# A change to a kernel

A Trainium2 kernel in Tile for eight cores. Each change is traced through the code before it is run; then its result is given, and at the end why.

## The inputs

From the reference program:

~~~python
kernel_name = 'mk_conv_attn_hybrid_d2_conv_nhwc1024_r4_ac42e3'
~~~

The reference program's inputs, by name, type and shape, before any split over the cores:

~~~text
x: bfloat16 [16, 16, 16, 256]
L0_conv_t: bfloat16 [16]
L0_conv_weights1: bfloat16 [16, 16, 16, 2]
L0_conv_ke_weights: bfloat16 [4, 8, 32]
L0_conv_ke_bias: bfloat16 [1, 1, 32]
L1_attn_W_q: bfloat16 [256, 256]
L1_attn_W_k: bfloat16 [256, 256]
L1_attn_W_v: bfloat16 [256, 256]
L1_attn_W_o: bfloat16 [256, 256]
L1_ffn_router_w: bfloat16 [256, 8]
L1_ffn_w_fc: bfloat16 [8, 256, 1024]
L1_ffn_w_proj: bfloat16 [8, 1024, 256]
~~~

## The kernel

This version passes the check below. Parts that the changes do not touch are left out, as marked.

~~~python
import math
import ml_dtypes
import numpy as np
import concourse.bass as bass
import concourse.tile as tile
from concourse import mybir
W = 96
F32 = mybir.dt.float32
BF16 = mybir.dt.bfloat16
ALU = mybir.AluOpType
AF = mybir.ActivationFunctionType
AX = mybir.AxisListType
NEG = -1.0e30
def input_shard_spec():
    return {"x": (("core_a", "core_b", "hbm"), None, None, None)}
def _consts():
    P = 128
    l = np.arange(256)
    m = np.arange(16)
    ang = 2 * np.pi * np.outer(l, m) / 256.0
    F = np.concatenate([np.cos(ang), -np.sin(ang)], axis=1)
    sc = np.where(m == 0, 1.0, 2.0) / 256.0
    Gr = (np.cos(ang) * sc).T
    Gi = (-np.sin(ang) * sc).T
    Gi[0] = 0.0
    G = np.concatenate([Gr, Gi], axis=0)
    q = np.arange(P)
# ... lines 28 to 38 stand in the diff
    gm = (q[:, None] // 8 == q[None, :] // 8) / 8.0
    half = 16
    fr = np.exp(np.float32(-math.log(10000.0)) * np.arange(half, dtype=np.float32) / np.float32(half)).astype(np.float32)
    ct = np.zeros((32, 3))
    ct[:, 0] = np.concatenate([fr, fr])
    ct[:, 1] = np.concatenate([np.zeros(16), np.full(16, 0.25)])
    ct[:, 2] = np.concatenate([np.zeros(16), np.full(16, np.pi / 2)])
    em = np.zeros((P, 16))
    k = np.arange(32)
# ... lines 48 to 54 stand in the diff
    P = 128
    can, cbn, cfn, ctn = _consts()
    ca_d = nc.inline_tensor(can, name="cst_a")
    cb_d = nc.inline_tensor(cbn, name="cst_b")
    cf_d = nc.inline_tensor(cfn, name="cst_f")
    ct_d = nc.inline_tensor(ctn, name="cst_t")
    out = outs[0]
    PE = mybir.EngineType.PE
    from contextlib import ExitStack, nullcontext
    with ExitStack() as st:
        cp = st.enter_context(tc.sbuf_pool(name="cp", bufs=1))
        wp = st.enter_context(tc.sbuf_pool(name="wp", bufs=1))
        sp = st.enter_context(tc.sbuf_pool(name="sp", bufs=2))
        ps = st.enter_context(tc.psum_pool(name="ps", bufs=2))
        pz = st.enter_context(tc.psum_pool(name="pz", bufs=1))
        def psum(tag, shape, dt, name):
            return (ps if tag in "abh" else pz).tile(shape, dt, name=name, tag=tag)
        x = []
        xv = ins["x"].rearrange("b t i c -> (b t i) c").rearrange("(n p) c -> p n c", p=P)
        def load(eng, shape, dt, src, name, pool=cp):
# ... lines 75 to 81 stand in the diff
        w8 = cp.tile([P, 16, 16, 2], BF16, name="w8")
        nc.sync.dma_start(out=w8[:].rearrange("p o x r -> p (o x r)"),
                          in_=ins["L0_conv_weights1"].rearrange("i o x r -> i (o x r)").partition_broadcast(8))
        cf = load(nc.sync, [P, cfn.shape[1]], F32, cf_d[:, :], "cf")
        keb = load(nc.sync, [32, 32], BF16, ins["L0_conv_ke_weights"].rearrange("h c m -> (h c) m"), "keb")
        kbb = load(nc.sync, [P, 32], BF16,
                   ins["L0_conv_ke_bias"].rearrange("a b m -> (a b m)").partition_broadcast(P), "kbb")
        Wqk = {}
        for nm in ("o", "q", "k", "v"):
# ... lines 91 to 115 stand in the diff
        WBA = cp.tile([P, 16, 4, 16], BF16, name="WBA")
        ab8 = cp.tile([P, 16, 16], BF16, name="ab8")
        awb = cp.tile([P, 2, 16], BF16, name="awb")
        rn = cp.tile([P, 16, 2], F32, name="rn")
        def timestep():
            v = nc.vector
            a_ = cp.tile([32, 16], F32, name="a_")
            u_ = cp.tile([32, 16], F32, name="u_")
            r_ = cp.tile([32, 16], F32, name="r_")
            v.tensor_scalar(a_[:], tb[:], freq, None, ALU.mult)
            yield
            v.tensor_scalar(u_[:], a_[:], 1.0 / (2 * math.pi), ph4, ALU.mult, ALU.add)
            yield
            MAGIC = 12582912.0
            v.tensor_scalar(u_[:], u_[:], MAGIC, None, ALU.add)
            yield
            v.tensor_scalar(u_[:], u_[:], MAGIC, None, ALU.subtract)
            yield
            C1 = 6.28125
            C2 = float(np.float32(np.round((2 * math.pi - C1) * 2**21) / 2**21))
            C3 = 2 * math.pi - C1 - C2
            src = a_
            for c in (C1, C2, C3):
                v.scalar_tensor_tensor(r_[:], u_[:], -c, src[:], ALU.mult, ALU.add)
                src = r_
                yield
            v.tensor_scalar(r_[:], r_[:], phs, 3.1415925, ALU.add, ALU.min)
            yield
            v.tensor_scalar(r_[:], r_[:], -3.1415925, None, ALU.max)
            nc.scalar.activation(E[:], r_[:], AF.Sin)
        kef = cp.tile([32, 32], F32, name="kef")
        def conv_weights():
# ... lines 148 to 154 stand in the diff
            return pt
        def conv_weights2(pt):
            nc.vector.tensor_tensor(wt[:].rearrange("p h x r -> p h (x r)"), pt[:],
                                    kbb[:].unsqueeze(1).to_broadcast([P, 2, 32]), ALU.add)
        w8r = w8[:].rearrange("p o x r -> p (x r) o")
        def expand(t):
            if t == 1:
                nc.scalar.activation(WBD[:, :, t, :], w8r, AF.Copy, scale=tm[:, t:t + 1])
            else:
                nc.vector.tensor_scalar(WBD[:, :, t, :], w8r, tm[:, t:t + 1], None, ALU.mult)
        a8 = cp.tile([P, 16, 16], F32, name="a8")
        sq8 = cp.tile([P, 16, 16, 2], F32, name="sq8")
        def abs_weights():
            nc.scalar.activation(sq8[:], w8[:], AF.Square)
        def abs_weights2():
            nc.gpsimd.tensor_tensor(a8[:], sq8[:, :, :, 0], sq8[:, :, :, 1], ALU.add)
        def expand_abs():
            for t in range(4):
                nc.vector.tensor_scalar(WBA[:, :, t, :], ab8[:], tm[:, t:t + 1], None, ALU.mult)
        def conv_norm():
            sq = cp.tile([P, 2, 16, 2], F32, name="sq")
            nc.vector.tensor_tensor(sq[:], wt[:], wt[:], ALU.mult)
            aw = cp.tile([P, 2, 16], F32, name="aw")
            nc.vector.tensor_tensor(aw[:], sq[:, :, :, 0], sq[:, :, :, 1], ALU.add)
# ... lines 179 to 185 stand in the diff
                    nc.tensor.matmul(pn[r, xx, :], WBA[r, xx].rearrange("p t o -> p (t o)"), awb[r, :, xx],
                                     start=True, stop=True)
            nc.vector.tensor_scalar(rn[:], pn[:], 1e-12, 1.0, ALU.add, ALU.max)
            nc.vector.reciprocal(rn[:], rn[:])
        WoT = cp.tile([P, 2, 256], BF16, name="WoT")
        A = cp.tile([P, 2, 256], BF16, name="A")
# ... lines 192 to 201 stand in the diff
        def router_b(pR):
            for k in range(2):
                nc.vector.scalar_tensor_tensor(Rc[:, k, :], pR[:], -1.0 / 256, Rf[:, k, :], ALU.mult, ALU.add)
# ... lines 205 to 236 stand in the diff
                    for ek in range(2):
                        nc.tensor.matmul(pBR[:, dk, :], Wqk["v"][:, ek, dk * 128:(dk + 1) * 128], WRhl[:, h, ek, :],
                                         start=(i == 0), stop=(i == 3))
                        i += 1
            nc.vector.tensor_copy(B[:, :, 256:264], pBR[:])
        def weight_products0():
            pw = psum("h", [P, 2, 256], BF16, "pw")
            for ek in range(2):
                for dk in range(2):
                    nc.tensor.transpose(pw[:, dk, ek * 128:(ek + 1) * 128], Wqk["o"][:, ek, dk * 128:(dk + 1) * 128], ident)
            nc.scalar.copy(WoT[:], pw[:])
        def weight_products1():
            pA = psum("h", [P, 2, 256], F32, "pA")
            for dk in range(2):
                for ek in range(2):
                    nc.tensor.matmul(pA[:, dk, :], Wqk["q"][:, ek, dk * 128:(dk + 1) * 128], Wqk["k"][:, ek, :],
                                     start=(ek == 0), stop=(ek == 1))
            nc.scalar.activation(A[:], pA[:], AF.Copy, scale=1.0 / 16)
        def weight_products2():
            pB = psum("h", [P, 2, 256], F32, "pB")
            for dk in range(2):
                for ek in range(2):
# ... lines 259 to 377 stand in the diff
            bs = sp.tile([P, 2, 6], F32, name="bs2")
            for n in range(2):
                nc.vector.bn_stats(bs[:, n, :], src[n])
            for n in range(2):
# ... lines 382 to 388 stand in the diff
            nc.vector.scalar_tensor_tensor(nmr[:], mv[:, 1, 0:1], -1.0, rs[:, 1:2], ALU.mult, ALU.mult)
            nc.vector.tensor_scalar(dst[:, 0, :], src[0], mv[:, 0, 0:1], rs[:, 0:1], ALU.subtract, ALU.mult)
            nc.scalar.activation(dst[:, 1, :], src[1], AF.Identity, bias=nmr[:], scale=rs[:, 1:2])
        T2s, lgs, Ms = {}, {}, {}
# ... lines 393 to 399 stand in the diff
            xn = cp.tile([P, 2, 256], BF16, name=f"xn{b}")
            rs1 = cp.tile([P, 2], F32, name=f"rs1{b}")
            src = [t[:] for t in pc]
            mv = ln_stats(src, rs1, f"1{b}")
            yield
            ln_apply(src, xn, mv, rs1, f"1{b}")
            T1 = cp.tile([P, 2, 256], F32, name=f"T1{b}")
            for n in range(2):
# ... lines 408 to 414 stand in the diff
                for k in range(2):
# ... lines 416 to 423 stand in the diff
            for dk in range(2):
                for k in range(2):
                    nc.tensor.matmul(pu[dk][:], A[:, k, dk * 128:(dk + 1) * 128], xnT[:, k, :],
                                     start=(k == 0), stop=(k == 1))
            nc.scalar.copy(uT[:, 0, :], pu[0][:])
            nc.vector.tensor_copy(uT[:, 1, :], pu[1][:])
            yield
            def values(n):
                pv = psum(tg, [P, 264], F32, "pv")
                for k in range(2):
# ... lines 434 to 441 stand in the diff
                for k in range(2):
                    nc.tensor.matmul(pS[qt][:, :kv], uT[:, k, qt * 128:(qt + 1) * 128],
                                     xnT[:, k, :kv], start=False, stop=(k == 1))
            values(1)
            yield
            T2 = cp.tile([P, 2, 256], F32, name=f"T2{b}")
            lg = cp.tile([P, 2, 8], F32, name=f"lg{b}")
            nmx, pr, sm, rsm, prT, pO = {}, {}, {}, {}, {}, {}
            for qt in (1, 0):
                kv = 128 * (qt + 1)
                nmx[qt] = sp.tile([P, 1], F32, name="nmx")
                nc.vector.tensor_reduce(nmx[qt][:], pS[qt][:, :kv], AX.X, ALU.max, negate=True)
                pr[qt] = sp.tile([P, 256], BF16, name="pr")
                sm[qt] = sp.tile([P, 1], F32, name="sm")
                exps[b] = nc.scalar.activation(pr[qt][:, :kv], pS[qt][:, :kv], AF.Exp, bias=nmx[qt][:],
                                               accum_out=sm[qt][:])
            yield
            for qt in (1, 0):
                kv = 128 * (qt + 1)
                rsm[qt] = sp.tile([P, 1], F32, name="rsm")
                nc.vector.reciprocal(rsm[qt][:], sm[qt][:])
                pT = psum(tg, [P, 256], BF16, "pT")
                for kt in range(qt + 1):
                    nc.tensor.transpose(pT[:, kt * 128:(kt + 1) * 128], pr[qt][:, kt * 128:(kt + 1) * 128], ident)
                prT[qt] = sp.tile([P, 256], BF16, name="prT")
# ... lines 467 to 477 stand in the diff
        exps, tls, Cs, wss = {}, {}, {}, {}
        def route_stage(b):
            tg = "ab"[b]
            T2, lg = T2s[b], lgs[b]
            top = cp.tile([P, 2, 8], F32, name=f"top{b}")
            tix = cp.tile([P, 2, 8], mybir.dt.uint32, name=f"tix{b}")
            for n in (1, 0):
                nc.vector.max(top[:, n, :], lg[:, n, :])
            xn2 = cp.tile([P, 2, 256], BF16, name=f"xn2{b}")
            rs2 = cp.tile([P, 2], F32, name=f"rs2{b}")
            src = [T2[:, 0, :], T2[:, 1, :]]
            mv = ln_stats(src, rs2, f"2{b}")
            for n in (1, 0):
                nc.vector.max_index(tix[:, n, :], top[:, n, :], lg[:, n, :])
            OH = cp.tile([P, 2, 2, 8], F32, name=f"OH{b}")
            nc.vector.tensor_tensor(OH[:], e8.unsqueeze(1).unsqueeze(1).to_broadcast([P, 2, 2, 8]),
                                    tix[:, :, 0:2].unsqueeze(3).to_broadcast([P, 2, 2, 8]), ALU.is_equal)
            M = cp.tile([P, 2, 8], BF16, name=f"M{b}")
            nc.vector.tensor_tensor(M[:], OH[:, :, 0, :], OH[:, :, 1, :], ALU.add)
            pp = psum(tg, [P, 2, 8], F32, "pp")
            nc.tensor.matmul(pp[:].rearrange("p a b -> p (a b)"), tri, M[:].rearrange("p a b -> p (a b)"),
                             start=True, stop=False, skip_group_check=True)
            nc.tensor.matmul(pp[:, 1, :], ones, M[:, 0, :], start=False, stop=True, skip_group_check=True)
            P1 = cp.tile([P, 2, 8], F32, name=f"P1{b}")
            nc.vector.scalar_tensor_tensor(P1[:], pp[:], 1.0, M[:], ALU.add, ALU.mult)
            Pm = cp.tile([P, 2, 8, W], BF16, name=f"Pm{b}")
            def onehot(e0, e1):
                for n in range(2):
                    nc.vector.tensor_tensor(Pm[:, n, e0:e1], iota1.unsqueeze(1).to_broadcast([P, e1 - e0, W]),
                                            P1[:, n, e0:e1].unsqueeze(2).to_broadcast([P, e1 - e0, W]), ALU.is_equal)
            onehot(0, 2)
            ln_apply(src, xn2, mv, rs2, f"2{b}")
            Ms[b] = (xn2, Pm)
            yield
            dl = cp.tile([P, 2], F32, name=f"dl{b}")
            nc.vector.tensor_tensor(dl[:], top[:, :, 0], top[:, :, 1], ALU.subtract)
            nc.vector.tensor_tensor(dl[:], dl[:], rs2[:], ALU.mult)
            th = cp.tile([P, 2], F32, name=f"th{b}")
            nc.scalar.activation(th[:], dl[:], AF.Tanh, scale=0.5)
            cw = cp.tile([P, 2, 2], F32, name=f"cw{b}")
            nc.vector.tensor_scalar(cw[:, :, 0], th[:], 0.5, 0.5, ALU.mult, ALU.add)
            nc.vector.tensor_scalar(cw[:, :, 1], th[:], -0.5, 0.5, ALU.mult, ALU.add)
            nc.vector.tensor_tensor(OH[:], OH[:], cw[:].unsqueeze(3).to_broadcast([P, 2, 2, 8]), ALU.mult)
            Cb = cp.tile([P, 2, 8], BF16, name=f"C{b}")
            nc.vector.tensor_tensor(Cb[:], OH[:, :, 0, :], OH[:, :, 1, :], ALU.add)
            for e in range(2, 8, 2):
                onehot(e, e + 2)
            Cs[b] = Cb
        def slot_weights(b):
            xn2, Pm = Ms[b]
            pws = psum("g", [W, 8], F32, "pws")
            for e in range(8):
                for n in range(2):
                    nc.tensor.matmul(pws[:, e:e + 1], Pm[:, n, e, :], Cs[b][:, n, e:e + 1], start=(n == 0), stop=(n == 1))
            ws = cp.tile([W, 8], F32, name=f"ws{b}")
            nc.vector.tensor_copy(ws[:], pws[:])
            wss[b] = ws
        xes, PTs, hTs, yTs, accs = {}, {}, {}, {}, {}
        def gather(s):
            b, e = divmod(s, 8)
            xn2, Pm = Ms[b]
            pg = psum("g", [P, 2, 2 * W], F32, "pgt")
            for k in range(2):
                for n in range(2):
                    nc.tensor.matmul(pg[:, k, :], xn2[:, n, k * 128:(k + 1) * 128],
                                     Pm[:, n, e:e + 2, :].rearrange("p e w -> p (e w)"), start=(n == 0), stop=(n == 1))
            xe = sp.tile([P, 2, 2 * W], BF16, name="xe")
            nc.vector.tensor_copy(xe[:], pg[:])
            for i in range(2):
                xes[s + i] = xe[:, :, i * W:(i + 1) * W]
        def weights_t(s):
            b, e = divmod(s, 8)
            Pm = Ms[b][1]
            ptr = psum("ab"[s // 8], [W, 2, 2, 128], BF16, "ptr")
            for i in range(2):
                for n in range(2):
                    nc.tensor.transpose(ptr[:, i, n, :], Pm[:, n, e + i, :], ident)
            PT = sp.tile([W, 2, 2, 128], BF16, name="PT")
# ... lines 556 to 558 left out
        def fc(s, hb):
            e = s % 8
            if hb == 0:
                hTs[s] = sp.tile([P, 8, W], BF16, name="hT")
            ph = psum("h", [P, 4, W], F32, "ph")
            for f4 in range(4):
                f = hb * 4 + f4
                for k in range(2):
                    nc.tensor.matmul(ph[:, f4, :], wfc[e][:, k, f * 128:(f + 1) * 128], xes[s][:, k, :],
                                     start=(k == 0), stop=(k == 1))
            with nullcontext():
                nc.scalar.activation(hTs[s][:, hb * 4:hb * 4 + 4, :], ph[:], AF.Gelu)
        def proj(s):
            e = s % 8
            py = psum("a", [P, 2, W], F32, "py")
            for dd in range(2):
                for f in range(8):
                    nc.tensor.matmul(py[:, dd, :], wpj[e][:, f, dd * 128:(dd + 1) * 128], hTs[s][:, f, :],
                                     start=(f == 0), stop=(f == 7))
            yT = sp.tile([P, 2, W], BF16, name="yT")
            nc.vector.tensor_copy(yT[:], py[:])
            yTs[s] = yT
        def proj_direct(s):
            e = s % 8
            py = psum("a", [W, 256], F32, "pyd")
            for f in range(8):
                nc.tensor.matmul(py[:], hTs[s][:, f, :], wpj[e][:, f, :], start=(f == 0), stop=(f == 7))
            y = sp.tile([W, 256], BF16, name="y")
            nc.vector.tensor_scalar(y[:], py[:], wss[s // 8][:, e:e + 1], None, ALU.mult)
            yTs[s] = y
        def yback(s):
            pyt = psum("ab"[s // 8], [W, 256], BF16, "pyt")
            for dd in range(2):
                nc.tensor.transpose(pyt[:, dd * 128:(dd + 1) * 128], yTs[s][:, dd, :], ident)
            y = sp.tile([W, 256], BF16, name="y")
            nc.vector.tensor_scalar(y[:], pyt[:], wss[s // 8][:, s % 8:s % 8 + 1], None, ALU.mult)
            yTs[s] = y
        def scatter(s):
            b, e = divmod(s, 8)
            if e == 0:
                accs[b] = psum("acc", [P, 2, 256], F32, "acc")
            acc = accs[b]
            for n in range(2):
                nc.tensor.matmul(acc[:, n, :], PTs[s][:, n, :], yTs[s][:], start=(e == 0 and n == 0), stop=(e == 7),
                                 skip_group_check=True)
        def send(b):
            acc, T2 = accs[b], T2s[b]
            mine = cp.tile([P, 2, 256], BF16, name=f"mine{b}")
            for n in range(2):
                nc.vector.tensor_tensor(mine[:, n, :], acc[:, n, :], T2[:, n, :], ALU.add)
            ev = cp.tile([P, 8, 2, 256], BF16, name=f"every{b}")
            with tc.collective(replica_groups=[list(range(8))], shared_outs=[ev[:]], sems=1) as cc:
                (recv,) = cc.sems
                cc.remote_dma_broadcast_einops(ev[:], mine[:], remote_sem=recv, repeat="R p n f -> S p R n f")
                cc.wait_inc(recv, 16, acquire=[ev[:]])
            of = out.rearrange("b t i c -> (b t i) c").rearrange("(r b n p) c -> b p r n c", r=8, b=2, p=P)
            for r in range(8):
                (nc.sync if r % 2 == 0 else nc.scalar).dma_start(out=of[b][:, r], in_=ev[:, r])
        def step(s):
            if s < 16:
                fc(s, 0)
                fc(s, 1)
            if s % 2 == 1 and s + 1 < 16:
                gather(s + 1)
            if 2 <= s < 18:
                if s - 2 < 15:
                    yback(s - 2)
            if s % 2 == 0 and s < 16:
                weights_t(s)
            if 1 <= s < 17:
                (proj if s - 1 < 15 else proj_direct)(s - 1)
            if 2 <= s < 18:
                scatter(s - 2)
        V_, S_, G_ = mybir.EngineType.DVE, mybir.EngineType.Activation, mybir.EngineType.Pool
        with tc.manual_schedule(engines={PE, V_, S_, G_}):
# ... lines 634 to 646 stand in the diff
            nc.gpsimd.tensor_copy(kef[:], keb[:])
            nc.gpsimd.tensor_copy(Rf[:], Rb[:])
            nc.scalar.preload_act_table(AF.Sqrt)
            pt = [None]
# ... lines 651 to 709 stand in the diff
        with tc.manual_schedule(engines={PE}):
            for s in range(10):
                if s == 7:
                    slot_weights(1)
                step(s)
        send(0)
        with tc.manual_schedule(engines={PE}):
            for s in range(10, 18):
                step(s)
        send(1)
~~~

## The check

Each version is built for the chip and then run in the instruction-level simulator with its race detector on. The run must end, and the outputs must be finite and agree with the reference within bounds. A version can fail by a data race, a semaphore race, a deadlock, NaN or inf, wrong values, a read of memory that it has not written, or a refusal by the build. The simulator fills memory that was never written with NaN and refuses most reads of bytes that still belong to an earlier tile. Tile gives a tile its slot at its first write; tiles of one tag take their slots in the order in which the code first writes them, while other ready work may be reordered; a deadlock over slots is found when the kernel is built.

## Change 1, to the kernel above

~~~diff
--- before.py
+++ after.py
@@ -28,11 +28,12 @@
     cmask = np.concatenate([np.zeros((P, P)), np.where(q[None, :] <= q[:, None], 0.0, NEG)], axis=1)
     tri = (q[:, None] < q[None, :]).astype(np.float64)
     Fp = F.reshape(2, P, 32).transpose(1, 0, 2).reshape(P, 64)
-    Gz = np.zeros((P, 2, 256))
-    for n in range(2):
-        Gz[32 * n:32 * n + 32, n] = G
-    GT = Gz[:64].reshape(64, 2, 2, P).transpose(3, 2, 1, 0).reshape(P, 256)
-    Gz = Gz.reshape(P, 512)
+    Gz = np.zeros((P, 4, 256))
+    for g in range(4):
+        Gz[32 * g:32 * g + 32, g] = G
+    GT = np.tile(G.reshape(32, 2, P).transpose(2, 1, 0), (1, 1, 4)).reshape(P, 256)
+    gb = (q[:, None] // 32 == np.arange(4)[None, :])
+    Gz = Gz.reshape(P, 1024)
     io = np.tile(np.arange(1, W + 1)[None, :], (P, 1))
     ca = np.concatenate([np.eye(P), Fp], axis=1).astype(ml_dtypes.bfloat16)
     cb = np.concatenate([Gz, cmask, tri, np.ones((P, P)), GT, io], axis=1).astype(ml_dtypes.bfloat16)
@@ -48,7 +49,7 @@
     em[:32] = (k[:, None] // 8 == np.arange(16)[None, :] % 4)
     tm = ((q[:, None] // 16) % 4 == np.arange(4)[None, :])
     e8 = np.tile(np.arange(8)[None, :], (P, 1))
-    cf = np.concatenate([gm, em, tm, e8], axis=1).astype(np.float32)
+    cf = np.concatenate([gm, em, tm, e8, gb], axis=1).astype(np.float32)
     return ca, cb, cf, ct.astype(np.float32)
 def kernel(tc, ins, outs):
     nc = tc.nc
@@ -75,7 +76,8 @@
             t = pool.tile(shape, dt, name=name)
             eng.dma_start(out=t[:], in_=src)
             return t
-        x.append(load(nc.sync, [P, 2, 256], BF16, xv[:, 0:2, :], "x0"))
+        xa = load(nc.sync, [P, 2, 2, 256], BF16, xv.rearrange("p (b n) c -> p b n c", b=2), "xa")
+        x = [xa[:, 0], xa[:, 1]]
         ca = load(nc.sync, [P, can.shape[1]], BF16, ca_d[:, :], "ca")
         tb = load(nc.sync, [32, 16], BF16, ins["L0_conv_t"][:].partition_broadcast(32), "tb")
         ct = load(nc.sync, [32, 3], F32, ct_d[:, :], "ct")
@@ -91,25 +93,25 @@
             Wqk[nm] = load(nc.gpsimd, [P, 2, 256], BF16, ins["L1_attn_W_" + nm].rearrange("(k p) d -> p k d", p=P), "W" + nm)
         Rb = load(nc.sync, [P, 2, 8], BF16, ins["L1_ffn_router_w"].rearrange("(k p) e -> p k e", p=P), "Rb")
         cb = load(nc.sync, [P, cbn.shape[1]], BF16, cb_d[:, :], "cb")
-        x.append(load(nc.sync, [P, 2, 256], BF16, xv[:, 2:4, :], "x1"))
         wfc, wpj = [], []
         for e in range(8):
             wfc.append(load(nc.sync, [P, 2, 1024], BF16, ins["L1_ffn_w_fc"][e].rearrange("(k p) f -> p k f", p=P), f"wfc{e}", wp))
             wpj.append(load(nc.sync, [P, 8, 256], BF16, ins["L1_ffn_w_proj"][e].rearrange("(k p) d -> p k d", p=P), f"wpj{e}", wp))
         ident = ca[:, 0:128]
         Fm = ca[:, 128:192].rearrange("p (k m) -> p k m", k=2)
-        Gz = cb[0:64, 0:512].rearrange("p (n l) -> p n l", n=2)
-        cmask = cb[:, 512:768]
-        tri = cb[:, 768:896]
-        ones = cb[:, 896:1024]
-        GT = cb[:, 1024:1280].rearrange("p (k n m) -> p k n m", k=2, n=2)
-        iota1 = cb[:, 1280:1280 + W]
+        Gz = cb[:, 0:1024].rearrange("p (g l) -> p g l", g=4)
+        cmask = cb[:, 1024:1280]
+        tri = cb[:, 1280:1408]
+        ones = cb[:, 1408:1536]
+        GT = cb[:, 1536:1792].rearrange("p (k m) -> p k m", k=2)
+        iota1 = cb[:, 1792:1792 + W]
         gm = cf[:, 0:128]
         em = cf[0:32, 128:144]
         tm = cf[:, 144:148]
         e8 = cf[:, 148:156]
+        gb = cf[:, 156:160]
         freq, ph4, phs = ct[:, 0:1], ct[:, 1:2], ct[:, 2:3]
-        mh = cp.tile([P, 2], F32, name="mh")
+        mh = cp.tile([P, 4], F32, name="mh")
         E = cp.tile([32, 16], F32, name="E")
         wt = cp.tile([P, 2, 16, 2], F32, name="wt")
         WBD = cp.tile([P, 32, 4, 16], BF16, name="WBD")
@@ -148,7 +150,7 @@
             Em = cp.tile([32, 16, 16], F32, name="Em")
             nc.vector.tensor_tensor(Em[:], E[:].unsqueeze(2).to_broadcast([32, 16, 16]),
                                     em.unsqueeze(1).to_broadcast([32, 16, 16]), ALU.mult)
-            pt = psum("g", [P, 2, 32], F32, "pt")
+            pt = psum("acc", [P, 2, 32], F32, "pt")
             for h in range(2):
                 nc.tensor.matmul(pt[:, h, :], Em[:].rearrange("k t i -> k (t i)")[:, h * 128:(h + 1) * 128], kef[:],
                                  start=True, stop=True)
@@ -179,7 +181,7 @@
             nc.scalar.activation(awb[:], aw[:], AF.Sqrt)
             nc.scalar.preload_act_table(AF.Exp)
         def conv_norm2():
-            pn = psum("g", [P, 16, 2], F32, "pn")
+            pn = psum("acc", [P, 16, 2], F32, "pn")
             for xx in range(16):
                 for g in range(2):
                     r = slice(64 * g, 64 * g + 64)
@@ -192,10 +194,10 @@
         B = cp.tile([P, 2, 264], BF16, name="B")
         Rc = cp.tile([P, 2, 8], F32, name="Rc")
         Rhl = cp.tile([P, 2, 16], BF16, name="Rhl")
-        GRhl = cp.tile([64, 2, 16], BF16, name="GRhl")
+        GRhl = cp.tile([P, 4, 16], BF16, name="GRhl")
         Rf = cp.tile([P, 2, 8], F32, name="Rf")
         def router_a():
-            pR = psum("g", [P, 8], F32, "pR")
+            pR = psum("acc", [P, 8], F32, "pR")
             for k in range(2):
                 nc.tensor.matmul(pR[:], ones, Rb[:, k, :], start=(k == 0), stop=(k == 1))
             return pR
@@ -205,32 +207,33 @@
             nc.vector.tensor_copy(Rhl[:, :, 0:8], Rc[:])
             nc.vector.tensor_tensor(Rhl[:, :, 8:16], Rc[:], Rhl[:, :, 0:8], ALU.subtract)
         def router_c():
-            pGR = psum("g", [64, 2, 8], F32, "pGR")
-            for n in range(2):
-                i = 0
-                for h in range(2):
-                    for k in range(2):
-                        nc.tensor.matmul(pGR[:, n, :], GT[:, k, n, :], Rhl[:, k, 8 * h:8 * h + 8],
-                                         start=(i == 0), stop=(i == 3))
-                        i += 1
-            pWR = psum("acc", [P, 2, 16], F32, "pWR")
+            pGR = psum("acc", [P, 8], F32, "pGR")
+            i = 0
+            for h in range(2):
+                for k in range(2):
+                    nc.tensor.matmul(pGR[:], GT[:, k, :], Rhl[:, k, 8 * h:8 * h + 8], start=(i == 0), stop=(i == 3))
+                    i += 1
+            pWR = psum("b", [P, 2, 16], F32, "pWR")
             for ek in range(2):
                 for dk in range(2):
                     nc.tensor.matmul(pWR[:, ek, :], Wqk["o"][:, dk, ek * 128:(ek + 1) * 128], Rhl[:, dk, :],
                                      start=(dk == 0), stop=(dk == 1))
             return pGR, pWR
         WR = cp.tile([P, 2, 8], F32, name="WR")
+        GR = cp.tile([P, 4, 8], F32, name="GR")
         wrh = cp.tile([P, 2, 8], F32, name="wrh")
         WRhl = cp.tile([P, 2, 2, 8], BF16, name="WRhl")
         def router_d(pGR, pWR):
             nc.vector.tensor_copy(wrh[:], pWR[:, :, 0:8])
-            nc.vector.tensor_copy(GRhl[:, :, 0:8], pGR[:])
+            gbb = gb.unsqueeze(2).to_broadcast([P, 4, 8])
+            nc.vector.tensor_tensor(GR[:], pGR[:].unsqueeze(1).to_broadcast([P, 4, 8]), gbb, ALU.mult)
             nc.vector.tensor_tensor(WR[:], pWR[:, :, 8:16], wrh[:], ALU.add)
-            nc.vector.tensor_tensor(GRhl[:, :, 8:16], pGR[:], GRhl[:, :, 0:8], ALU.subtract)
+            nc.vector.tensor_copy(GRhl[:, :, 0:8], GR[:])
+            nc.vector.tensor_tensor(GRhl[:, :, 8:16], GR[:], GRhl[:, :, 0:8], ALU.subtract)
             nc.vector.tensor_copy(WRhl[:, 0], WR[:])
             nc.vector.tensor_tensor(WRhl[:, 1], WR[:], WRhl[:, 0], ALU.subtract)
         def router_e():
-            pBR = psum("g", [P, 2, 8], F32, "pBR")
+            pBR = psum("acc", [P, 2, 8], F32, "pBR")
             for dk in range(2):
                 i = 0
                 for h in range(2):
@@ -259,119 +262,127 @@
                     nc.tensor.matmul(pB[:, dk, :], Wqk["v"][:, ek, dk * 128:(dk + 1) * 128], WoT[:, ek, :],
                                      start=(ek == 0), stop=(ek == 1))
             nc.scalar.copy(B[:, :, 0:256], pB[:])
-        T1s, TLs = {}, {}
-        def conv_px(b):
-            px = psum("ab"[b], [P, 2, 256], BF16, "px")
-            for k in range(2):
-                for n in range(2):
-                    nc.tensor.transpose(px[:, k, n * 128:(n + 1) * 128], x[b][:, n, k * 128:(k + 1) * 128], ident)
-            return px
-        def conv_front(b, px, fill=lambda: None):
-            tg = "ab"[b]
-            xT = cp.tile([P, 2, 256], BF16, name=f"xT{b}")
-            gst = cp.tile([P, 2, 2], F32, name=f"gst{b}")
-            bs = sp.tile([P, 2, 6], F32, name="bs")
-            for k in range(2):
-                nc.vector.bn_stats(bs[:, k, :], px[:, k, :])
-            nc.scalar.copy(xT[:], px[:])
+        xT = cp.tile([P, 2, 2, 256], BF16, name="xT")
+        def conv_px():
+            pxs = []
+            for b in range(2):
+                px = psum("ab"[b], [P, 2, 256], BF16, "px")
+                for k in range(2):
+                    for n in range(2):
+                        nc.tensor.transpose(px[:, k, n * 128:(n + 1) * 128], x[b][:, n, k * 128:(k + 1) * 128], ident)
+                pxs.append(px)
+            return pxs
+        def conv_front(pxs, fill):
+            gst = cp.tile([P, 2, 2, 2], F32, name="gst")
+            bs = cp.tile([P, 2, 2, 6], F32, name="bs")
+            for b in range(2):
+                for k in range(2):
+                    nc.vector.bn_stats(bs[:, b, k, :], pxs[b][:, k, :])
+                nc.scalar.copy(xT[:, b], pxs[b][:])
+            for b in range(2):
+                for k in range(2):
+                    nc.vector.bn_aggr(gst[:, b, k, :], bs[:, b, k, :])
+                    fill()
+            gs4 = gst[:].rearrange("p b k s -> p (b k) s")
+            g2 = cp.tile([P, 4], F32, name="g2")
+            nc.vector.tensor_tensor(g2[:], gs4[:, :, 0], gs4[:, :, 0], ALU.mult)
             fill()
-            for k in range(2):
-                nc.vector.bn_aggr(gst[:, k, :], bs[:, k, :])
-                fill()
-            g2 = cp.tile([P, 2], F32, name=f"g2{b}")
-            nc.vector.tensor_tensor(g2[:], gst[:, :, 0], gst[:, :, 0], ALU.mult)
-            fill()
-            nc.vector.tensor_tensor(gst[:, :, 1], gst[:, :, 1], g2[:], ALU.add)
+            nc.vector.tensor_tensor(gs4[:, :, 1], gs4[:, :, 1], g2[:], ALU.add)
             for _ in range(5):
                 fill()
-            return xT, gst
-        def conv_pg(b, gst):
-            pg = psum("ab"[b], [P, 2, 2], F32, "pg")
-            nc.tensor.matmul(pg[:].rearrange("p a b -> p (a b)"), gm, gst[:].rearrange("p a b -> p (a b)"),
+            return gs4
+        def conv_pg(gs4):
+            pg = psum("g", [P, 4, 2], F32, "pg")
+            nc.tensor.matmul(pg[:].rearrange("p a b -> p (a b)"), gm, gs4.rearrange("p a b -> p (a b)"),
                              start=True, stop=True)
             return pg
-        def conv_front2(b, pg, fill=lambda: None):
-            gs = cp.tile([P, 2, 2], F32, name=f"gs{b}")
+        def conv_front2(pg, fill):
+            gs = cp.tile([P, 4, 2], F32, name="gs")
             nc.vector.tensor_copy(gs[:], pg[:])
-            gv = cp.tile([P, 2], F32, name=f"gv{b}")
+            gv = cp.tile([P, 4], F32, name="gv")
             nc.vector.tensor_tensor(gv[:], gs[:, :, 0], gs[:, :, 0], ALU.mult)
             nc.vector.scalar_tensor_tensor(gv[:], gs[:, :, 1], 1e-5, gv[:], ALU.add, ALU.subtract)
-            grs = cp.tile([P, 2], F32, name=f"grs{b}")
+            grs = cp.tile([P, 4], F32, name="grs")
             nc.gpsimd.tensor_tensor(grs[:], gv[:], mh[:], ALU.pow)
-            nm = cp.tile([P, 2, 2], BF16, name=f"nm{b}")
+            nm = cp.tile([P, 2, 4], BF16, name="nm")
             nc.vector.tensor_scalar(nm[:, 0, :], gs[:, :, 0], -1.0, None, ALU.mult)
             nc.vector.scalar_tensor_tensor(nm[:, 1, :], gs[:, :, 0], -1.0, nm[:, 0, :], ALU.mult, ALU.subtract)
             fill()
-            Fs = cp.tile([P, 2, 32], BF16, name=f"Fs{b}")
-            for k in range(2):
-                nc.vector.tensor_scalar(Fs[:, k, :], Fm[:, k, :], grs[:, k:k + 1], None, ALU.mult)
+            Fs = cp.tile([P, 2, 2, 32], BF16, name="Fs")
+            for b in range(2):
+                nc.vector.tensor_tensor(Fs[:, b], Fm, grs[:, 2 * b:2 * b + 2].unsqueeze(2).to_broadcast([P, 2, 32]),
+                                        ALU.mult)
             return nm, Fs
-        def conv_mid(b, xT, nm, Fs):
-            tg = "ab"[b]
-            pf = psum(tg, [P, 2, 2, 16], F32, "pf")
-            first = True
-            for j in range(2):
-                for k in range(2):
-                    nc.tensor.matmul(pf[:].rearrange("p n r x -> p n (r x)"), nm[:, j, k:k + 1].to_broadcast([P, P]),
-                                     Fs[:, k, :].unsqueeze(1).to_broadcast([P, 2, 32]), start=first, stop=False,
-                                     skip_group_check=True)
-                    first = False
-            for n in range(2):
-                for k in range(2):
-                    nc.tensor.matmul(pf[:, n].rearrange("p r x -> p (r x)"), xT[:, k, n * 128:(n + 1) * 128], Fs[:, k, :],
-                                     start=False, stop=(k == 1), skip_group_check=True)
+        def conv_mid(nm, Fs):
+            pf = psum("g", [P, 2, 2, 2, 16], F32, "pf")
+            for b in range(2):
+                first = True
+                for j in range(2):
+                    for k in range(2):
+                        nc.tensor.matmul(pf[:, b].rearrange("p n r x -> p n (r x)"),
+                                         nm[:, j, 2 * b + k:2 * b + k + 1].to_broadcast([P, P]),
+                                         Fs[:, b, k, :].unsqueeze(1).to_broadcast([P, 2, 32]),
+                                         start=(first and b == 0), stop=False, skip_group_check=True)
+                        first = False
+                for n in range(2):
+                    for k in range(2):
+                        nc.tensor.matmul(pf[:, b, n].rearrange("p r x -> p (r x)"), xT[:, b, k, n * 128:(n + 1) * 128],
+                                         Fs[:, b, k, :], start=False, stop=(k == 1), skip_group_check=True)
             return pf
-        def conv_mid2(b, pf):
-            tg = "ab"[b]
-            Z = cp.tile([P, 16, 6], BF16, name=f"Z{b}")
-            t1 = cp.tile([P, 2, 2, 16], F32, name=f"t1{b}")
-            t2 = cp.tile([P, 2, 2, 16], F32, name=f"t2{b}")
+        Z = cp.tile([P, 16, 3, 2, 2], BF16, name="Z")
+        def conv_mid2(pf):
+            t1 = cp.tile([P, 2, 2, 2, 16], F32, name="t1")
+            t2 = cp.tile([P, 2, 2, 2, 16], F32, name="t2")
             wre = wt[:, :, :, 0].unsqueeze(2).to_broadcast([P, 2, 2, 16])
             wim = wt[:, :, :, 1].unsqueeze(2).to_broadcast([P, 2, 2, 16])
-            nc.vector.tensor_tensor(t1[:], pf[:], wre, ALU.mult)
-            nc.vector.tensor_tensor(t2[:], pf[:], wim, ALU.mult)
-            zv = Z[:].rearrange("p x q -> p q x")
-            nc.vector.tensor_tensor(zv[:, 2:4, :], t1[:, :, 0, :], t2[:, :, 1, :], ALU.subtract)
-            nc.vector.tensor_tensor(zv[:, 4:6, :], t1[:, :, 1, :], t2[:, :, 0, :], ALU.add)
-            nc.vector.scalar_tensor_tensor(zv[:, 0:2, :], t1[:, :, 1, :], -1.0, t2[:, :, 0, :], ALU.mult, ALU.subtract)
-            return Z
-        def conv_mix(b, Z, po, x0, x1):
-            for xx in range(x0, x1):
+            for b in range(2):
+                nc.vector.tensor_tensor(t1[:, b], pf[:, b], wre, ALU.mult)
+                nc.vector.tensor_tensor(t2[:, b], pf[:, b], wim, ALU.mult)
+            zv = Z[:].rearrange("p x c b h -> p c b h x")
+            nc.vector.tensor_tensor(zv[:, 1], t1[:, :, :, 0, :], t2[:, :, :, 1, :], ALU.subtract)
+            nc.vector.tensor_tensor(zv[:, 2], t1[:, :, :, 1, :], t2[:, :, :, 0, :], ALU.add)
+            nc.vector.scalar_tensor_tensor(zv[:, 0], t1[:, :, :, 1, :], -1.0, t2[:, :, :, 0, :], ALU.mult, ALU.subtract)
+        def conv_mix(po):
+            for xx in range(16):
                 for ri in range(2):
                     for g in range(2):
                         r = slice(64 * g, 64 * g + 64)
-                        nc.tensor.matmul(po[r, xx, :], WBD[r, 2 * xx + ri].rearrange("p t o -> p (t o)"),
-                                         Z[r, xx, 2 - 2 * ri:6 - 2 * ri], start=(ri == 0), stop=(ri == 1))
-        def conv_back(b, xT, po):
-            tg = "ab"[b]
-            xb = x[b]
-            OF = cp.tile([P, 2, 2, 16], BF16, name=f"OF{b}")
-            nc.vector.tensor_tensor(OF[:], po[:].rearrange("p x (r h) -> p h r x", r=2),
-                                    rn[:].rearrange("p x h -> p h x").unsqueeze(2).to_broadcast([P, 2, 2, 16]), ALU.mult)
-            yield
-            pot = psum(tg, [64, 128], BF16, "pot")
-            nc.tensor.transpose(pot[:], OF[:].rearrange("p h r x -> p (h r x)"), ident)
-            OFT = cp.tile([64, 128], BF16, name=f"OFT{b}")
+                        nc.tensor.matmul(po[r, xx], WBD[r, 2 * xx + ri].rearrange("p t o -> p (t o)"),
+                                         Z[r, xx, 1 - ri:3 - ri].rearrange("p c b h -> p (c b h)"),
+                                         start=(ri == 0), stop=(ri == 1))
+        def conv_back(po):
+            OF = cp.tile([P, 2, 2, 2, 16], BF16, name="OF")
+            pov = po[:].rearrange("p x (r b h) -> p b h r x", r=2, b=2)
+            rnb = rn[:].rearrange("p x h -> p h x").unsqueeze(2).to_broadcast([P, 2, 2, 16])
+            for b in range(2):
+                nc.vector.tensor_tensor(OF[:, b], pov[:, b], rnb, ALU.mult)
+            yield
+            pot = psum("g", [P, P], BF16, "pot")
+            nc.tensor.transpose(pot[:], OF[:].rearrange("p b h r x -> p (b h r x)"), ident)
+            OFT = cp.tile([P, P], BF16, name="OFT")
             nc.vector.tensor_copy(OFT[:], pot[:])
-            pc = [psum("ah"[n] if b == 0 else tg, [P, 256], F32, "pc") for n in range(2)]
-            for n in range(2):
-                nc.tensor.matmul(pc[n][:], ident, xb[:, n, :], start=True, stop=False)
-            yield
-            for n in range(2):
-                nc.tensor.matmul(pc[n][:], OFT[:], Gz[:, n, :], start=False, stop=True)
+            pc = {}
+            for b in range(2):
+                pc[b] = [psum("ab"[b], [P, 256], F32, "pc") for n in range(2)]
+                for n in range(2):
+                    nc.tensor.matmul(pc[b][n][:], ident, x[b][:, n, :], start=True, stop=False)
+            yield
+            for b in range(2):
+                for n in range(2):
+                    nc.tensor.matmul(pc[b][n][:], OFT[:], Gz[:, 2 * b + n, :], start=False, stop=True)
             yield pc, OFT
-        def token_logits(b, xT, OFT):
-            tl = psum("acc" if b == 0 else "b", [P, 2, 8], F32, "tlp")
-            for n in range(2):
+        def token_logits(OFT):
+            tl = psum("g", [P, 4, 8], F32, "tlp")
+            for g in range(4):
+                b, n = divmod(g, 2)
                 for k in range(2):
                     for h in range(2):
-                        nc.tensor.matmul(tl[:, n, :], xT[:, k, n * 128:(n + 1) * 128], Rhl[:, k, 8 * h:8 * h + 8],
+                        nc.tensor.matmul(tl[:, g, :], xT[:, b, k, n * 128:(n + 1) * 128], Rhl[:, k, 8 * h:8 * h + 8],
                                          start=(k == 0 and h == 0), stop=False)
                 for h in range(2):
-                    nc.tensor.matmul(tl[:, n, :], OFT[:], GRhl[:, n, 8 * h:8 * h + 8],
-                                     start=False, stop=(h == 1))
-            t = cp.tile([P, 2, 8], F32, name=f"tl{b}")
-            nc.scalar.copy(t[:], tl[:])
+                    nc.tensor.matmul(tl[:, g, :], OFT[:], GRhl[:, g, 8 * h:8 * h + 8], start=False, stop=(h == 1))
+            t = cp.tile([P, 2, 2, 8], F32, name="tl")
+            nc.scalar.copy(t[:].rearrange("p b n e -> p (b n) e"), tl[:])
             return t
         def ln_stats(src, rs_out, nm):
             mv = cp.tile([P, 2, 2], F32, name="mv" + nm)
@@ -382,7 +393,7 @@
                 nc.vector.bn_aggr(mv[:, n, :], bs[:, n, :])
             ve = cp.tile([P, 2], F32, name="ve" + nm)
             nc.vector.tensor_scalar(ve[:], mv[:, :, 1], 1e-5, None, ALU.add)
-            nc.gpsimd.tensor_tensor(rs_out[:], ve[:], mh[:], ALU.pow)
+            nc.gpsimd.tensor_tensor(rs_out[:], ve[:], mh[:, 0:2], ALU.pow)
             return mv
         def ln_apply(src, dst, mv, rs, nm):
             nmr = cp.tile([P, 1], F32, name="nmr" + nm)
@@ -393,7 +404,7 @@
         def mask(b, pS):
             for qt in (1, 0):
                 kv = 128 * (qt + 1)
-                pS[qt] = psum("hb"[b], [P, 256], F32, "pS")
+                pS[qt] = psum("h" if b == 0 else ("acc", "g")[qt], [P, 256], F32, "pS")
                 nc.tensor.matmul(pS[qt][:, :kv], ident, cmask[:, 256 - kv:256], start=True, stop=False)
         def attn_stage(b, pc, tl):
             tg = "ab"[b]
@@ -408,7 +419,7 @@
                 nc.scalar.copy(T1[:, n, :], pc[n][:])
             xnT = cp.tile([P, 2, 256], BF16, name=f"xnT{b}")
             yield
-            pxt = psum(tg, [P, 2, 256], BF16, "pxt")
+            pxt = psum("h" if b == 0 else "acc", [P, 2, 256], BF16, "pxt")
             for n in range(2):
                 if n:
                     yield
@@ -416,8 +427,7 @@
                     nc.tensor.transpose(pxt[:, k, n * 128:(n + 1) * 128], xn[:, n, k * 128:(k + 1) * 128], ident)
             nc.vector.tensor_copy(xnT[:], pxt[:])
             pS, V = {}, cp.tile([P, 2, 264], BF16, name=f"V{b}")
-            if b == 0:
-                mask(b, pS)
+            mask(b, pS)
             yield
             uT = cp.tile([P, 2, 256], BF16, name=f"uT{b}")
             pu = [psum(tg, [P, 256], F32, "pu") for _ in range(2)]
@@ -434,8 +444,6 @@
                     nc.tensor.matmul(pv[:], xnT[:, k, n * 128:(n + 1) * 128], B[:, k, :],
                                      start=(k == 0), stop=(k == 1))
                 nc.scalar.copy(V[:, n, :], pv[:])
-            if b:
-                mask(b, pS)
             values(0)
             for qt in (1, 0):
                 kv = 128 * (qt + 1)
@@ -467,11 +475,11 @@
                 nc.vector.tensor_copy(prT[qt][:, :kv], pT[:, :kv])
             yield
             for qt in (1, 0):
-                pO[qt] = psum("h" if b == 0 else tg, [P, 264], F32, "pO")
+                pO[qt] = psum("h" if b == 0 else ("acc", "g")[qt], [P, 264], F32, "pO")
                 for kt in range(qt + 1):
                     nc.tensor.matmul(pO[qt][:], prT[qt][:, kt * 128:(kt + 1) * 128], V[:, kt, :],
                                      start=(kt == 0), stop=(kt == qt))
-                nc.vector.scalar_tensor_tensor(lg[:, qt, :], pO[qt][:, 256:264], rsm[qt][:], tls[b][:, qt, :], ALU.mult, ALU.add)
+                nc.vector.scalar_tensor_tensor(lg[:, qt, :], pO[qt][:, 256:264], rsm[qt][:], tls[0][:, b, qt, :], ALU.mult, ALU.add)
                 nc.vector.scalar_tensor_tensor(T2[:, qt, :], pO[qt][:, 0:256], rsm[qt][:], T1[:, qt, :], ALU.mult, ALU.add)
             T2s[b], lgs[b] = T2, lg
             yield
@@ -634,13 +642,12 @@
             nc.gpsimd.memset(mh[:], -0.5)
             nc.scalar.preload_act_table(AF.Sin)
             ts = timestep()
-            res = []
-            px0 = conv_px(0)
-            xT0, gst0 = conv_front(0, px0, lambda: next(ts, None))
+            pxs = conv_px()
+            gs4 = conv_front(pxs, lambda: next(ts, None))
             for _ in ts:
                 pass
             expand(1)
-            pg0 = conv_pg(0, gst0)
+            pg = conv_pg(gs4)
             weight_products0()
             abs_weights()
             weight_products1()
@@ -651,59 +658,45 @@
             def fill():
                 expand(0)
                 pt[0] = conv_weights()
-            nm0, Fs0 = conv_front2(0, pg0, fill)
+                expand(2)
+            nm, Fs = conv_front2(pg, fill)
             abs_weights2()
-            expand(2)
             expand(3)
-            pf0 = conv_mid(0, xT0, nm0, Fs0)
+            pf = conv_mid(nm, Fs)
             conv_weights2(pt[0])
             pR = router_a()
-            px1 = conv_px(1)
-            Z0 = conv_mid2(0, pf0)
+            conv_mid2(pf)
             nc.scalar.activation(ab8[:].rearrange("p x o -> p o x"), a8[:], AF.Sqrt)
             conv_norm()
-            po0 = psum("a", [P, 16, 4], F32, "po")
-            conv_mix(0, Z0, po0, 0, 16)
+            po = psum("a", [P, 16, 8], F32, "po")
+            conv_mix(po)
             expand_abs()
             router_b(pR)
-            xT1, gst1 = conv_front(1, px1)
             conv_norm2()
-            cb0 = conv_back(0, xT0, po0)
-            next(cb0)
+            cbk = conv_back(po)
+            next(cbk)
             pGR, pWR = router_c()
-            next(cb0)
-            pc0, OFT0 = next(cb0)
+            next(cbk)
+            pc, OFT = next(cbk)
             router_d(pGR, pWR)
-            at0 = attn_stage(0, pc0, None)
-            next(at0)
-            pg1 = conv_pg(1, gst1)
+            at = [attn_stage(b, pc[b], None) for b in range(2)]
+            next(at[0])
+            weight_products2()
             router_e()
-            weight_products2()
-            nm1, Fs1 = conv_front2(1, pg1, lambda: next(at0))
-            tls[0] = token_logits(0, xT0, OFT0)
-            next(at0)
-            pf1 = conv_mid(1, xT1, nm1, Fs1)
-            next(at0)
-            Z1 = conv_mid2(1, pf1)
-            next(at0)
-            po1 = psum("b", [P, 16, 4], F32, "po")
-            next(at0)
-            conv_mix(1, Z1, po1, 0, 10)
-            next(at0)
-            conv_mix(1, Z1, po1, 10, 16)
-            next(at0)
-            cb1 = conv_back(1, xT1, po1)
-            next(cb1)
-            next(at0)
-        next(cb1)
-        pc1, OFT1 = next(cb1)
+            next(at[1])
+            next(at[0])
+            tls[0] = token_logits(OFT)
+            while True:
+                for b in range(2):
+                    if next(at[b], at) is at:
+                        at[b] = None
+                if at[0] is None and at[1] is None:
+                    break
+                at = [a or iter(()) for a in at]
         ro0 = route_stage(0)
         next(ro0)
         gather(0)
         next(ro0, None)
-        tls[1] = token_logits(1, xT1, OFT1)
-        for _ in attn_stage(1, pc1, None):
-            pass
         slot_weights(0)
         for _ in route_stage(1):
             pass
~~~

### Trace

1. The diff in order.
 - `_consts`: Gz becomes 4 blocks on 128 rows, GT is tiled four times, and `gb` is added to cf.
 - x: one tile `xa` replaces two loads. cb columns are renumbered, and mh is 4 wide.
 - PSUM tags: pt, pn, pR, pGR and pBR move to "acc", and pWR moves to "b".
 - Router: GRhl is 128 rows, and GR is new.
 - Convolution: both halves run at once, with pg, pf, pot and tl in "g", px in "a"/"b", po in "a", pc in "a"/"b".
 - Attention: for b=1, pxt, pS and pO use "acc"/"g"; mask comes early for both; tls is a single tile.
 - Driver: the two attention generators are interleaved inside the four-engine manual schedule.

2. Columns. cb: Gz 1024, cmask to 1280, tri to 1408, ones to 1536, GT to 1792, then iota W. The slices agree. cf: 128+16+4+8 = 156, gb to 160. These agree too. cb grows by 512 bf16, 1 KiB per partition, which is small.

3. x. `xv` is [P,4,256]; "(b n)" with b=2 gives tiles 0,1 for b=0 and 2,3 for b=1, as the old 0:2 and 2:4. Every use indexes `x[b][:, n, ...]`, which `xa[:, b]` supports.

4. Statistics. `gst` [P,2,2,2] is fully written by four `bn_aggr` before gs4 is squared. `fill` is called 10 times; `timestep` has 8 yields, and `next(ts, None)` tolerates the end. `mh[:]` at 4 columns matches gv [P,4], and the memset comes first on Pool. `ln_stats` takes `mh[:, 0:2]`, which matches ve.

5. Does `start=(first and b == 0)` spoil the b=1 half of pf? pf is 128 floats in one bank. The first matmul writes 128 partitions. The Trainium skill's PSUM page says such a start clears bits over the whole 2 KiB bank in those quadrants, and a later matmul overwrites where the bit is clear. So b=1, j=0, k=0 overwrites columns 64..127 and the rest add. No later start occurs in pf. Closed.

6. Z and mix. c=0 is minus imaginary, 1 real, 2 imaginary. ri=0 takes 1:3, ri=1 takes 0:2, as the old 2:6 and 0:4. po[r, xx] is 8 columns in (c b h); `pov` splits it as (r b h). At xx=0, 7 and 15, both ri matmuls of each half finish before the next xx starts, and the two g halves lie in different quadrants. The DVE operands have at most three free dims; in the `scalar_tensor_tensor`, b and n merge (64 and 32 in t1, 2 and 1 in zv).

7. Inverse transform. OFT row = 64b+32h+16r+x. Gz block g=2b+n is nonzero on rows 32g..32g+31, so h=n of half b is selected. Token logits: pGR row m holds G[m%32]·R, masked by gb into block g, then split high and low. Every row of GR is written by one broadcast multiply with a single PSUM input. Correct.

8. Early slots, "g" and "acc" with one buffer each.
 - g: pg, released by the gs copy; pf, by t1/t2; pot, by the OFT copy; tl.
 - acc: pt, by `conv_weights2`; pR, by `router_b`, which precedes `conv_norm2`; pn, by rn; pGR, by `router_d`; pBR.
 Each release is before the next first write in code order.

9. "b", two buffers: px1, pWR, pc[1][0], pc[1][1]. The first pc takes px1's slot. Does pc[1][1] deadlock, needing pWR freed while its readers, `wrh` and `WR` in `router_d`, come later in the code? On DVE, after the OFT copy, nothing precedes `router_d`. Its first ops read pWR and pGR, whose matmuls were issued on PE in `router_c`, before the pc matmuls. So PE stands at the pc[1][1] identity matmul, DVE proceeds through wrh, GR and WR, and the slot frees. No DVE op on that path needs a later PE instruction. There is no cycle with a per-engine order; how `manual_schedule` treats order across engines is not visible, and this is the narrowest place.

10. "a": px0, po, pc[0][0] in px0's slot, pc[0][1] in po's after both OF multiplies. These multiplies precede on DVE.

11. Generator rounds. Before the loop at[0] has run two segments and at[1] one, and `tls[0]` is set.
 - Round 1: pxt0 in h beside pB; at[1] applies its norm and copies T1.
 - Round 2: pS0 twice in h, after pB's copy to B and the xnT0 copy; pxt1 in acc after pBR.
 - Round 3: pu0 twice in a after T1; pS1[1] in g after the ACT copy of tl, pS1[0] in acc after the xnT1 copy.
 - Round 4: pv0 in a; pu1 in b.
 - Round 5: exp 0; pv1 in b.
 - Round 6: pT0 in a; exp 1.
 - Round 7: pO0 in h after exp 0; pT1 in b.
 - Round 8: at[0] ends; pO1 in g and acc after exp 1.
 - Round 9: at[1] ends.
 Every slot wait points backwards in code.

12. Do the shared two-buffer `sp` tags collide, since pr, sm, rsm and prT serve both halves? Half 1 writes pr and sm in round 6 after half 0's transposes and reciprocals of the same round. It writes rsm and prT in round 7 after half 0's pO matmuls and T2 ops. nmx was read in round 5. Each wait refers to earlier work, so order holds.

13. Loop end. `next(at[b], at) is at` marks exhaustion; `a or iter(())` replaces None. Round 8 sets at[0] None, round 9 both, then break.

14. Banks in open groups: pS1 in g and acc keep their masks from round 3 to round 4; no other tile of those tags is written between, so no start clears their bits. tl's four groups complete one after another. After the loop, `gather(0)` in g follows pO1[1], and pp takes "a"; both releases lie earlier in code.

15. Weighing. No index, shape or ordering fault was found. The riskiest access is the first write of pc[1][1] over pWR, closed by `nc.vector.tensor_tensor(WR[:], pWR[:, :, 8:16], wrh[:], ALU.add)`, which waits on nothing later on PE. The forecast is that the version passes, with a deadlock at that slot as the main alternative.

Verdict before the run: it passes the check (chance of passing: 77 in 100).

### Result

The version passed the check.

## Why change 1 passed

A near version deadlocked:

~~~text
concourse.bass_interp.DeadlockException: Deadlock detected!
Tile pxt_549 (needed by I-550, InstMatmult from kernel.py::427) is waiting for a slot of tag 'h' of pool 'ps' (bufs=2); all of that tag's slots are held by pS_545, pS_547.
If the tiles on a line above must be live at the same time, raise bufs= for their tag or give some of them another tag.
Core 0, ins I-551, InstMatmult from kernel.py::427 deadlocked waiting for instruction I-550, InstMatmult from kernel.py::427 to start in instruction I-551
Core 0, ins I-555, InstMatmult from kernel.py::436 deadlocked waiting for instruction I-551, InstMatmult from kernel.py::427 to start in instruction I-555
[cut]
~~~

From that version to this one:

~~~diff
--- before.py
+++ after.py
@@ -420,5 +420,5 @@
             xnT = cp.tile([P, 2, 256], BF16, name=f"xnT{b}")
             yield
-            pxt = psum("h", [P, 2, 256], BF16, "pxt")
+            pxt = psum("h" if b == 0 else "acc", [P, 2, 256], BF16, "pxt")
             for n in range(2):
                 if n:
~~~

The easiest place to break is the second round of the interleaved loop. There `at[0]` runs `mask(0)`, which opens both `pS` tiles in the two "h" slots, and straight after it `at[1]` reaches its first `pxt` transpose.

Those `pS` tiles are freed only after `nc.vector.tensor_reduce` and the `AF.Exp` activation of half 0. These need the `uT`·`xnT` matmuls, which the code places on TensorE in round 4, behind the `pxt` transposes. If `pxt` of half 1 also asked for "h", TensorE would wait at it for a release that depends on its own later matmuls.

The near version does that: tile `pxt_549` waits on "h", held by `pS_545` and `pS_547`. I-551 waits for I-550, and I-555 (likely a `pu` matmul) for I-551.

The line `psum("h" if b == 0 else "acc", ...)` prevents it. The last "acc" tile before it is `pBR`, read out to `B` in `router_e`, which comes before the loop. The next "acc" tile, `pS[0]` of half 1, follows the copy to `xnT`.

The rule comes from the message and the code: a slot's release must not depend on work queued behind the tile that waits for it.

On a chip. No chip run of this version is shown, and a pass in the simulator leaves that open.

The trace in hindsight. The forecast was right. Step 11 decided it: its round list puts "pS0 twice in h" and "pxt1 in acc after pBR" in the same round, and the recount of segments gives the same. It did not say that "h" there would be a cycle, and step 15 named the `pc[1][1]` slot as the riskiest instead; the near version broke at `pxt`. One detail of step 14 is false: half 1 adds its `uT`·`xnT` matmuls to `pS` in round 5, not round 4, as step 11's own list implies. Its conclusion stands, since no other "g" or "acc" tile is written between round 3 and round 5. Recounted: 10 fills against 8 yields, 128 floats in `pf`, 156 to 160 for `gb`, 1 KiB growth of `cb`. The doubt of step 9, how order across engines is kept for `pc[1][1]` over `pWR`, is settled by the pass for the build and the simulator.

To carry over. When two generators are interleaved on an engine kept in program order, list at each turn which PSUM slots the other half still holds. A tile may not take a tag when all of that tag's slots are held by tiles whose release needs matmuls issued after it.
